# A change to a kernel

A Trainium2 kernel in raw Bass. Each change is traced through the code before it is run; then its result is given, and at the end why.

## The inputs

The reference program's inputs, by name, type and shape:

~~~text
x: float32 [4, 256, 256]
ctx_2048: float32 [4, 256, 256]
g_xattn: float32 [2]
g_ffn: float32 [2]
L0_xattn_w: float32 [256]
L0_xattn_u: float32 [256]
L0_ffn_w_gate: float32 [1024, 256]
L0_ffn_w_up: float32 [1024, 256]
L0_ffn_w_down: float32 [256, 1024]
L1_xattn_Wq: float32 [256, 256]
L1_xattn_Wk: float32 [256, 256]
L1_xattn_Wv: float32 [256, 256]
L1_ffn_gate_w: float32 [64, 256]
L1_ffn_gu_w: float32 [64, 128, 256]
L1_ffn_dp_w: float32 [64, 256, 64]
L1_ffn_sh_gate_w: float32 [64, 256]
L1_ffn_sh_up_w: float32 [64, 256]
L1_ffn_sh_down_w: float32 [256, 64]
L1_ffn_sh_gate1_w: float32 [1, 256]
~~~

## The kernel

This version passes the check below. Parts that the changes do not touch are left out, as marked.

~~~python
from contextlib import ExitStack
import numpy as np
import concourse.bass as bass
from concourse import mybir
F32 = mybir.dt.float32
F16 = mybir.dt.float16
BF16 = mybir.dt.bfloat16
I32 = mybir.dt.int32
ALU = mybir.AluOpType
ACT = mybir.ActivationFunctionType
AX = mybir.AxisListType
P = 128
B, S, D = 4, 256, 256
NT = B * S
TT = NT // P
HT = TT // 2
HALF = NT // 2
DK = D // P
INNER = 1024
KI = INNER // P
HEADS, HD = 32, 8
GROUPS = HEADS // 4
E, EI = 64, 64
# ... lines 24 to 36 left out
UNSCALE = 1.0 / (ACT_SCALE * W_SCALE)
ROUTING_SCALE = 2.0 ** -6
DOWN_UNSCALE = 1.0 / (ACT_SCALE * W_SCALE * ROUTING_SCALE * W_SCALE)
def bass_flamingo(nc, x_in, ctxT_in, wkv_in, g_in, ffn_in, proj_in, gate_in, gu_in, dp_in,
                  identf_in, identh_in, routing, out):
    with ExitStack() as stack:
        def sb(name, shape, dt=F32):
            return stack.enter_context(nc.sbuf_tensor(name, shape, dt))
        def sem(name):
            return stack.enter_context(nc.semaphore(name))
# ... lines 47 to 56 left out
        magic = sb("magic", [P, 4])
# ... lines 58 to 67 left out
        KT = sb("KT", [P, GROUPS, NT], F16)
# ... lines 69 to 78 left out
        ss = sb("ss", [P, HT * HEADS])
# ... lines 80 to 123 left out
        regO = sb("regO", [P, 6144])
        fst = [cut(regO, 2048 * i, 2048) for i in range(3)]
        oT = cut(regO, 0, 4096).rearrange("p (b g n) -> p b g n", b=2, g=GROUPS)
        QT = cut(regO, 4096, 2048).bitcast(F16).rearrange("p (g t) -> p g t", g=GROUPS)
# ... lines 128 to 133 left out
        rws = sb("rws", [P, 4])
# ... lines 135 to 150 left out
        def bank(i, n=1):
            return ps[:, 512 * i:512 * (i + n)]
        ld_x = [sem(f"ld_x{i}") for i in range(2)]
# ... lines 154 to 167 left out
        xn_ready = sem("xn_ready")
        xn_turned = sem("xn_turned")
        kT_ready = sem("kT_ready")
        abs_done = sem("abs_done")
# ... lines 172 to 177 stand in the diff
        exp_done = sem("exp_done")
        den_ready = sem("den_ready")
        recip_ready = sem("recip_ready")
        y_ready = sem("y_ready")
# ... lines 182 to 204 left out
        sq_read = sem("sq_read")
# ... lines 206 to 209 left out
        qk_ready = sem("qk_ready")
        hH_ready = sem("hH_ready")
        hL_ready = sem("hL_ready")
# ... lines 213 to 250 left out
        EARLY = 3
        SPLIT_AT = {e: e - EARLY if e < PAIRS else e + 4 for e in range(EARLY, ENTRIES)}
        SPLIT_IN = {c: e for e, c in SPLIT_AT.items()}
# ... lines 254 to 315 stand in the diff
            (24, "B"): [("norm", 11)], (24, "C"): [("turn", 11)], (25, "A"): [("low_halves", 11)],
            (25, "B"): [("logits", 1)], (26, "A"): [("weigh", 1)], (27, "A"): [("turn_weights", 1)],
        }
# ... lines 319 to 330 left out
        def _(sp):
            sp.dma_start(x[:, 0:HT, :], x_rows[:, 0:HT, :]).then_inc(ld_x[0], 16)
# ... lines 333 to 337 left out
            for i in range(3):
                sp.dma_start(fst[i], ffn_in[:, i, :]).then_inc(ld_ffn[i], 16)
            sp.dma_start(proj[:, :, :], proj_in).then_inc(ld_proj, 16)
            sp.dma_start(gate[:, :, :], gate_in).then_inc(ld_proj, 16)
            sp.dma_start(x[:, HT:TT, :], x_rows[:, HT:TT, :]).then_inc(ld_x[1], 16)
            def load_entry(e):
# ... lines 344 to 347 left out
                if p == SHARED:
                    to = mst[:, e % NS, 0:2 * DK * P].rearrange("p (b n) -> p b n", n=P)
                    of = gu_in[:, p, :].rearrange("p (b n) -> p b n", n=P)[:, :, 0:EI]
                    for i in range(2):
                        rows = slice(i * EI, (i + 1) * EI)
                        sp.dma_start(to[:, :, rows], of).then_inc(ld_pair[e % NS], 16)
                        sp.dma_start(mst[rows, e % NS, 2 * DK * P:PW], dp_in[0:EI, p, :]).then_inc(ld_pair[e % NS], 16)
# ... lines 355 to 369 left out
            sp.wait_ge(y_turned, TT)
# ... lines 371 to 388 left out
        def _(act):
            done = [0]
            def post(ins):
                done[0] += 1
                ins.then_inc(a_ord, 1)
            def settle():
                act.wait_ge(a_ord, done[0])
            event = [0]
            def first_root(n):
                e = event[0]
                event[0] += 1
                act.wait_ge(var_ready, e + 1)
                post(nc.scalar.activation(lnv[:, 0:n], ve[:, e % 2, 0:n], ACT.Ln))
                settle()
                nc.scalar.activation(root[:, e % 2, 0:n], lnv[:, 0:n], ACT.Exp, scale=-0.5).then_inc(root_ready, 1)
# ... lines 404 to 411 stand in the diff
                                     accum_out=asum[:, m:m + 1]).then_inc(abs_done, 1)
# ... lines 413 to 427 stand in the diff
                pairs = ((("A2", -1.0, nwkv[:, 0, s:s + 1]), ("E2", 1.0, wkv[:, 0, s:s + 1])),
                         (("A", -1.0, wkv[:, 1, s:s + 1]), ("E", 1.0, nwkv[:, 1, s:s + 1])))
                for i in range(2):
                    act.wait_ge(scan_done, c + 1)
                    if c < 2 or i == 0:
                        for n, sign, b in pairs[i]:
                            post(nc.scalar.activation(wk[n][:, s, :], gap, ACT.Relu, bias=b, scale=sign))
                        settle()
                        for n, sign, b in pairs[i]:
                            nc.scalar.activation(wk[n][:, s, :], wk[n][:, s, :], ACT.Exp, scale=-1.0).then_inc(exp_done, 1)
                    else:
                        act.wait_ge(clamp_done, 2 * (c - 2) + 2)
                        for n, sign, b in pairs[i]:
                            nc.scalar.activation(wk[n][:, s, :], wk[n][:, s, :], ACT.Exp, scale=-sign).then_inc(exp_done, 1)
            def reciprocal_guess(c):
                s = c % 2
                act.wait_ge(den_ready, c + 1)
                post(nc.scalar.activation(wk["A"][:, s, :], wk["EV"][:, s, :], ACT.Ln))
                settle()
                nc.scalar.activation(wk["A"][:, s, :], wk["A"][:, s, :], ACT.Exp, scale=-1.0).then_inc(recip_ready, 1)
            def project(n, src):
                j, t = n % HT, row_tile(n)
                act.wait_ge(proj_done, n + 1)
                if n >= HT:
                    act.wait_ge(repL, n - HT + 1)
                post(nc.scalar.activation(kc[:, j, :], src[:, 0:D], ACT.Copy, scale=UNSCALE))
                if n >= 2:
                    act.wait_ge(sq_read, n - 1)
                nc.scalar.activation(sq[:, n % 2, :], src[:, 0:D], ACT.Square, scale=UNSCALE).then_inc(sq_ready, 1)
                if of_keys(n):
                    post(nc.scalar.activation(vaug[:, t, :, 0:HD],
                                              src[:, D:2 * D].rearrange("p (h d) -> p h d", h=HEADS),
                                              ACT.Copy, scale=UNSCALE))
                settle()
                act.wait_ge(sq_ready, n + 1)
                nc.scalar.nop().then_inc(proj_read, 1)
            def split(n):
                act.wait_ge(kn_ready, n + 1)
                if n >= 2:
                    act.wait_ge(rep_turned, n - 1)
                dst = rep[:, n % 2, :, 0:4:2, :] if of_keys(n) else rep[:, n % 2, :, 0:2, :]
                src = kc[:, n % HT, :].rearrange("p (h d) -> p h d", h=HEADS).unsqueeze(2).broadcast_to([P, HEADS, 2, HD])
# ... lines 470 to 476 stand in the diff
                a, b = NORM_TILES[q]
                act.wait_ge(xn_turned, q + 1)
                for k in range(DK):
                    nc.scalar.copy(hH[:, k, a * P:b * P], bank(b0 + k)[:, 0:(b - a) * P]).then_inc(hH_ready, 1)
            def tokens_to_integers(h):
                for j in range(HT):
                    t = h * HT + j
                    act.wait_ge(qs_ready, h + 1)
                    nc.scalar.activation(xn[:, t, :], xn[:, t, :], ACT.Identity,
                                         bias=magic[:, 0:1], scale=rqs[:, t:t + 1]).then_inc(xz_ready, 1)
            def turned_integers(h, b0):
                act.wait_ge(xn_turned, FFN_NORMS[h] + 1)
                if h == 1:
                    act.wait_ge(up_done, HT)
                for k in range(DK):
                    nc.scalar.activation(xq[:, k, :], bank(b0 + k), ACT.Identity, bias=magic[:, 1:2]).then_inc(xq_ready, 1)
            def keys_before_steps(h, b0):
                act.wait_ge(xn_turned, STEP_NORMS[h] + 1)
# ... lines 495 to 498 left out
            def ffn_silu(t):
                act.wait_ge(gate_done, t + 1)
                if t >= 1:
                    act.wait_ge(hp_done, t)
                nc.scalar.activation(fsg, bank(2, 2), ACT.Silu, scale=sgs[:, t:t + 1]).then_inc(silu_done, 1)
            def wide_silu(t, i):
# ... lines 505 to 508 left out
                nc.scalar.activation(cut(fsg, 512 * i, 512), bank((4, 7)[i]), ACT.Silu,
                                     scale=sgs[:, t:t + 1]).then_inc(wsilu_done, 1)
            def ffn_scale(t):
# ... lines 512 to 514 left out
                nc.scalar.activation(fz, fhp[:, t % 2, :], ACT.Identity, bias=magic[:, 0:1],
                                     scale=rhs[:, t:t + 1]).then_inc(hz_ready, 1)
            def ffn_turned(t, b0):
                act.wait_ge(hz_turned, t + 1)
                if t >= 2:
                    act.wait_ge(down_done, t - 1)
                if t == HT + 1:
                    act.wait_ge(WT_stored, 16)
                nc.scalar.activation(hq[:, t % 2, :, :], bank(b0, 2).rearrange("p (k t) -> p k t", k=KI), ACT.Identity,
                                     bias=magic[:, 1:2]).then_inc(hq_ready, 1)
            def probabilities(u, b0):
# ... lines 526 to 530 left out
                nc.scalar.activation(Ex[u % NE], bank(b0, 2).rearrange("p (j n) -> p j n", j=2),
                                     ACT.Exp, scale=float(HD) ** -0.5).then_inc(prob_ready, 1)
            def weights_high(e):
# ... lines 534 to 536 left out
                nc.scalar.activation(mwH[e % NW], mst[:, e % NS, :], ACT.Copy, scale=W_SCALE).then_inc(mwH_ready, 1)
            def exp_logits(h):
# ... lines 539 to 541 left out
                nc.scalar.activation(ez[:, :], LG[:, :, E], ACT.Exp, scale=-1.0).then_inc(ex_ready, 1)
            def turned_weights(h, b):
# ... lines 544 to 546 left out
                nc.scalar.activation(WT[0:E + 1, :], bank(b)[0:E + 1, :], ACT.Copy,
                                     scale=ROUTING_SCALE).then_inc(WT_ready, 1)
# ... lines 549 to 554 left out
            nc.scalar.activation(ctxH[:, :, :], ctxT[:, :, :], ACT.Copy, scale=ACT_SCALE).then_inc(splitH, 1)
            keys_before_steps(0, 0)
            act.wait_ge(wkv_negated, 1)
            exponentials(0)
            exponentials(1)
# ... lines 560 to 565 left out
            nc.scalar.activation(projH[:, :, :], proj[:, :, :], ACT.Copy, scale=W_SCALE).then_inc(splitH, 1)
            nc.scalar.activation(gateH[:, :, :], gate[:, :, :], ACT.Copy, scale=W_SCALE).then_inc(splitH, 1)
            to_integers(0)
            to_integers(1)
# ... lines 570 to 610 stand in the diff
                for name, i in BESIDE.get(n, ()):
                    if name == "project":
                        project(i, bank(6 + i % 2))
# ... lines 614 to 620 stand in the diff
                        if i in STEP_NORMS:
                            keys_before_steps(1, 6)
                        elif i in FFN_NORMS:
                            turned_integers(1, 6)
                        else:
                            high_halves(i, 6)
                    elif name == "exponentials":
                        exponentials(i)
                    elif name == "quotient":
                        reciprocal_guess(i)
                    elif name == "integers":
                        tokens_to_integers(i)
# ... lines 633 to 638 stand in the diff
            exp_logits(0)
            nc.scalar.preload_act_table(ACT.Silu)
            def beside(c, place):
                for name, i in SIDE.get((c, place), ()):
                    if name == "wide_a":
                        wide_silu(i, 0)
                    elif name == "wide_b":
                        wide_silu(i, 1)
                    elif name == "scale":
                        ffn_scale(i)
                    elif name == "hidden":
                        ffn_turned(i, 4)
                    elif name == "project":
                        project(i, bank(6 + i % 2))
                    elif name == "split":
                        split(i)
                    elif name == "turn_rows":
                        turned_rows(i, bank(6 + i % 2))
                    elif name == "turn":
                        high_halves(i, 6)
# ... lines 659 to 664 left out
            def experts_silu(c):
# ... lines 666 to 672 left out
                if c in BY_TANH:
                    nc.scalar.activation(sgm[:, c % 2, :], bank(gate_bank(c)), ACT.Tanh,
                                         scale=0.5 * UNSCALE).then_inc(esilu_done, 1)
                else:
                    nc.scalar.activation(sgm[:, c % 2, :], bank(gate_bank(c)), ACT.Silu,
                                         scale=UNSCALE).then_inc(esilu_done, 1)
# ... lines 679 to 701 left out
        def _(dve):
            done = [0]
            def post(ins):
                done[0] += 1
                ins.then_inc(v_ord, 1)
            def settle():
                dve.wait_ge(v_ord, done[0])
# ... lines 709 to 713 left out
            def root_begin(src, n, mul, eps):
                e = begun[0]
                begun[0] += 1
                V.tensor_scalar(ve[:, e % 2, 0:n], src, mul, eps, ALU.mult, ALU.add).then_inc(var_ready, 1)
            def root_end(n, gain):
                e = ended[0]
                ended[0] += 1
                v, r = ve[:, e % 2, 0:n], root[:, e % 2, 0:n]
                dve.wait_ge(var_ready, e + 1)
                dve.wait_ge(root_ready, e + 1)
                link(V.tensor_tensor(newt[:, 0:n], v, r, ALU.mult))
                link(V.tensor_tensor(newt[:, 0:n], newt[:, 0:n], r, ALU.mult))
                link(V.tensor_scalar(newt[:, 0:n], newt[:, 0:n], -0.5 * gain, 1.5 * gain, ALU.mult, ALU.add))
                link(V.tensor_tensor(rstd[:, 0:n], newt[:, 0:n], r, ALU.mult))
# ... lines 728 to 736 left out
            def stats(q):
# ... lines 738 to 746 left out
            def norm(q):
# ... lines 748 to 753 left out
                if q in FORMER:
                    dve.wait_ge(xn_turned, FORMER[q] + 1)
# ... lines 756 to 767 left out
            def running_max(c):
# ... lines 769 to 781 left out
                V.tensor_scalar(W["A"], W["GAP"], u, 0.0, ALU.add, ALU.min).then_inc(clamp_done, 1)
                V.tensor_scalar(W["E"], W["GAP"], u, 0.0, ALU.add, ALU.max).then_inc(clamp_done, 1)
            def sums_a(c):
# ... lines 785 to 790 left out
            def sums_b(c):
# ... lines 792 to 797 left out
                post(V.tensor_tensor(W["GAP"], W["A"], Z["Pn"][:, :, 0:S], ALU.mult))
                post(V.tensor_tensor(W["A2"], W["E"], v, ALU.mult))
                settle()
            def sums_c(c):
# ... lines 802 to 804 left out
            def quotient(c):
# ... lines 806 to 808 left out
                post(V.tensor_tensor(W["EV"], W["EV"], W["A"], ALU.mult))
                post(V.tensor_tensor(W["GAP"], W["GAP"], W["A"], ALU.mult))
                settle()
                V.scalar_tensor_tensor(YN[:, s, :], wk["EV"][:, s, :], -2.0, wk["GAP"][:, s, :],
                                       ALU.add, ALU.mult).then_inc(y_ready, 1)
            def weight_scales():
                dve.wait_ge(abs_summed, 1)
                link(V.tensor_scalar(ws[:, 0:3], bank(7)[:, 0:3], 1.0 / (INNER * D), Q_EPS, ALU.mult, ALU.add))
                post(V.tensor_scalar(wdt[:, :], ws[:, 2:3], tg[:, 1:2], None, ALU.mult))
                V.reciprocal(rws[:, 0:3], ws[:, 0:3]).then_inc(ws_ready, 1)
# ... lines 819 to 844 stand in the diff
                    by = rstd[:, (n - a) * HEADS:(n - a + 1) * HEADS]
                    V.tensor_tensor(head_rows, head_rows, by.unsqueeze(2).broadcast_to([P, HEADS, HD]),
                                    ALU.mult).then_inc(kn_ready, 1)
                dve.wait_ge(kn_ready, b)
            def split_low(n):
                dve.wait_ge(repH, n + 1)
                R = rep[:, n % 2]
                src = kc[:, n % HT, :].rearrange("p (h d) -> p h d", h=HEADS).unsqueeze(2).broadcast_to([P, HEADS, 2, HD])
                hi, lo = (R[:, :, 0:4:2, :], R[:, :, 1:4:2, :]) if of_keys(n) else (R[:, :, 0:2, :], R[:, :, 2:4, :])
# ... lines 854 to 860 stand in the diff
                a, b = NORM_TILES[q]
                for k in range(DK):
                    dve.wait_ge(hH_ready, halves_before(q) + k + 1)
                    V.tensor_tensor(hL[:, k, a * P:b * P], bank(b0 + k)[:, 0:(b - a) * P], hH[:, k, a * P:b * P],
                                    ALU.subtract).then_inc(hL_ready, 1)
            def add_y(h, b0):
# ... lines 867 to 872 left out
            def token_scales(h):
                settle()
# ... lines 875 to 877 left out
                post(V.tensor_scalar(sus[:, hs], qs[:, hs], ws[:, 1:2], None, ALU.mult))
                post(V.tensor_scalar(sgs[:, hs], qs[:, hs], ws[:, 0:1], None, ALU.mult))
                V.reciprocal(rqs[:, hs], qs[:, hs]).then_inc(qs_ready, 1)
                settle()
# ... lines 882 to 887 left out
            def ffn_inner(t):
                dve.wait_ge(silu_done, t + 1)
                dve.wait_ge(up_done, t + 1)
                if t >= 2:
                    dve.wait_ge(hz_ready, t - 1)
                V.scalar_tensor_tensor(fhp[:, t % 2, :], bank(4, 2), sus[:, t:t + 1], fsg, ALU.mult, ALU.mult).then_inc(hp_done, 1)
                dve.wait_ge(hp_done, t + 1)
                hidden_scale(t)
# ... lines 896 to 907 left out
            def ffn_residual(t):
                dve.wait_ge(down_done, t + 1)
                V.scalar_tensor_tensor(x[:, t, :], bank(6)[:, 0:D], so[:, t:t + 1], x[:, t, :],
                                       ALU.mult, ALU.add).then_inc(x2_done, 1)
                dve.wait_ge(x2_done, t + 1)
# ... lines 913 to 917 left out
            def heads_out(t, b0):
# ... lines 919 to 967 left out
            dve.wait_ge(ld_x[0], 16)
# ... lines 969 to 971 left out
            post(V.tensor_scalar(ntg[:, :], tg[:, :], -1.0, None, ALU.mult))
            post(V.tensor_scalar(tgd[:, :], tg[:, 3:4], DOWN_UNSCALE, None, ALU.mult))
# ... lines 974 to 977 left out
            running_max(0)
            running_max(1)
            for c in range(2):
                sums_a(c)
                sums_b(c)
                sums_c(c)
            weight_scales()
            quotient(0)
            quotient(1)
            add_y(0, 0)
            stats(1)
            low_part(1, projL, projH, proj, W_SCALE)
            norm(1)
            token_scales(0)
# ... lines 992 to 1034 stand in the diff
                for name, i in BESIDE.get(n, ()):
                    if name == "project":
                        row_sums(i)
                    elif name == "stats":
                        stats(i)
# ... lines 1040 to 1046 stand in the diff
                        turned_rows(i, bank(6 + i % 2))
                    elif name == "running_max":
                        running_max(i)
                    elif name == "exponentials":
                        clamps(i)
                    elif name == "sums_a":
                        sums_a(i)
                    elif name == "sums_b":
                        sums_b(i)
                    elif name == "sums_c":
                        sums_c(i)
                    elif name == "quotient":
                        quotient(i)
                    elif name == "heads_out":
                        heads_out(i, 6)
                    elif name == "add_y":
                        add_y(1, 6)
                    elif name == "integers":
                        token_scales(i)
                    elif name == "turn" and i in SPLIT_NORMS:
# ... lines 1067 to 1070 left out
            stats(7)
            weights_low(0)
            norm(7)
            weights_low(1)
            low_halves(7, 6)
# ... lines 1076 to 1078 left out
            def beside(c, place):
                for name, i in SIDE.get((c, place), ()):
                    if name == "inner_a":
                        wide_inner(i, 0)
                    elif name == "inner_b":
                        wide_inner(i, 1)
                    elif name == "residual":
                        ffn_residual(i)
                    elif name == "row_sums":
                        row_sums(i)
                    elif name == "stats":
                        stats(i)
# ... lines 1091 to 1097 stand in the diff
                        split_low(i)
                    elif name == "values":
                        heads_sum(i, 6)
                    elif name == "heads_out":
                        heads_out(i, 6)
# ... lines 1103 to 1111 left out
            def experts_product(c):
                dve.wait_ge(esilu_done, c + 1)
                rows = sgm[:, c % 2, :]
                if c in BY_TANH:
                    V.scalar_tensor_tensor(rows, rows, 1.0, bank(gate_bank(c)), ALU.add, ALU.mult).then_inc(ea_done, 1)
                    dve.wait_ge(ea_done, 1 + BY_TANH.index(c))
                dve.wait_ge(eup_done, c + 1)
                V.tensor_tensor(rows, bank(gate_bank(c) + 1), rows, ALU.mult).then_inc(et_done, 1)
            def experts_weighted(c):
# ... lines 1121 to 1125 left out
                rows = inter[:, c % 2, :]
# ... lines 1127 to 1129 left out
                else:
                    V.tensor_tensor(rows, route[:, c % NR, :], sgm[:, c % 2, :], ALU.mult).then_inc(inter_ready, 1)
# ... lines 1132 to 1155 left out
        def _(pe):
# ... lines 1157 to 1162 left out
            def turn_norm(q, b0):
                a, b = NORM_TILES[q]
                for k in range(DK):
                    if q in FFN_NORMS:
                        take(b0 + k, (xq_ready, DK * FFN_NORMS.index(q) + k + 1))
                    elif q in STEP_NORMS:
                        take(b0 + k, (kT_ready, DK * STEP_NORMS.index(q) + k + 1))
                    else:
                        take(b0 + k, (hL_ready, halves_before(q) + k + 1))
                for t in range(a, b):
                    if q in FFN_NORMS:
                        pe.wait_ge(xz_ready, t + 1)
                    else:
                        pe.wait_ge(xn_ready, normed_rows(q) + t - a + 1)
                    for k in range(DK):
                        mm = T.transpose(bank(b0 + k)[:, (t - a) * P:(t - a + 1) * P], xn[:, t, k * P:(k + 1) * P], identf[:, :])
                mm.then_inc(xn_turned, 1)
# ... lines 1180 to 1186 left out
            def project(n, b):
                t = row_tile(n)
                take(b, (proj_read, n + 1))
                if of_keys(n):
# ... lines 1191 to 1197 stand in the diff
                           lambda k: projH[:, k, cols], lambda k: projL[:, k, cols]).then_inc(proj_done, 1)
            def turn_rows(n, b):
                take(b, (qk_ready, n + 1))
                pe.wait_ge(repL, n + 1)
                for g in range(GROUPS):
                    mm = T.transpose(bank(b).bitcast(F16)[:, g * P:(g + 1) * P],
                                     rep[:, n % 2, 4 * g:4 * g + 4, :, :], identh[:, :])
                mm.then_inc(rep_turned, 1)
# ... lines 1206 to 1238 left out
            def turn_hidden(t, b0):
                for b in (b0, b0 + 1):
                    take(b, (hq_ready, t + 1))
                pe.wait_ge(hz_ready, t + 1)
                for k in range(KI):
                    mm = T.transpose(bank(b0 + k // 4)[:, (k % 4) * P:(k % 4 + 1) * P], fz[:, k * P:(k + 1) * P], identf[:, :])
                mm.then_inc(hz_turned, 1)
            def narrow(t):
                take(6, (x2_done, t + 1))
                pe.wait_ge(hq_ready, t + 1)
                pe.wait_ge(fw_ready, 3)
                for k in range(KI):
                    mm = T.matmul(bank(6)[:, 0:D], hq[:, t % 2, k, :], fwd[:, k, :], start=(k == 0), stop=(k == KI - 1))
# ... lines 1252 to 1258 stand in the diff
                    for jj in range(2):
                        r = 32 * (2 * jp + jj)
                        mm = T.matmul(bank(b0 + jj)[:, mt * S:(mt + 1) * S],
                                      KT[r:r + 32, g, b * S + mt * P:b * S + (mt + 1) * P],
                                      QT[r:r + 32, g, (b % 2) * S:(b % 2 + 1) * S], start=True, stop=True)
# ... lines 1264 to 1275 left out
            def heads_out(t, b0):
# ... lines 1277 to 1283 left out
            def logits(h):
                take(7, (LG_ready, h + 1))
                pe.wait_ge(hL_ready, halves_before((7, 11)[h]) + DK)
# ... lines 1287 to 1303 left out
            turn_norm(0, 0)
# ... lines 1305 to 1309 left out
            project(0, 0)
            project(1, 1)
            turn_norm(1, 2)
            pe.wait_ge(fw_ready, 1)
            pe.wait_ge(xq_ready, DK)
            gate_product(0)
            pe.wait_ge(fw_ready, 2)
            up_product(0)
            gate_product(1)
# ... lines 1319 to 1341 stand in the diff
                if n >= 1:
                    weighted_values(n - 1, 4 + (n - 1) % 2)
                for name, i in BESIDE.get(n, ()):
                    if name == "project":
                        project(i, 6 + i % 2)
                    elif name == "turn_rows":
                        turn_rows(i, 6 + i % 2)
                    elif name == "turn":
                        turn_norm(i, 6)
                    elif name == "heads_out":
                        heads_out(i, 6)
                    elif name == "add_y":
                        turn_y(1, 6)
# ... lines 1355 to 1360 stand in the diff
                for name, i in SIDE.get((c, place), ()):
                    if name == "turn_weights":
                        turn_weights(i)
                    elif name == "wide_a":
                        wide_products(i, 0)
                    elif name == "wide_b":
                        wide_products(i, 1)
                    elif name == "project":
                        project(i, 6 + i % 2)
                    elif name == "hidden":
                        turn_hidden(i, 4)
                    elif name == "narrow":
                        narrow(i)
                    elif name == "turn":
                        turn_norm(i, 6)
                    elif name == "turn_rows":
                        turn_rows(i, 6 + i % 2)
# ... lines 1378 to 1385 left out
            def experts_in(c, i):
# ... lines 1387 to 1390 left out
                if i == 0:
                    pe.wait_ge(mwH_ready, ENTRY[c] + 1)
                    pe.wait_ge(mwL_ready, ENTRY[c] + 1)
                    if h >= 1:
                        pe.wait_ge(hL_ready, halves_before(11) + DK)
# ... lines 1396 to 1402 left out
            def shared_in(dst, s, i):
                n = 0
                for k in range(DK):
                    for w, a in ((mwH, hH), (mwH, hL), (mwL, hH)):
                        for half in range(2):
                            rows = slice(half * EI, (half + 1) * EI)
# ... lines 1409 to 1413 left out
            def shared_out(c, s):
                for k in range(DK):
                    at = slice(2 * DK * P + k * P, 2 * DK * P + (k + 1) * P)
                    for n, (w, a) in enumerate(((mwH, inH), (mwH, inL), (mwL, inH))):
                        for half in range(2):
                            rows = slice(half * EI, (half + 1) * EI)
# ... lines 1420 to 1466 left out
def kernel(x, ctx_2048, g_xattn, g_ffn, L0_xattn_w, L0_xattn_u, L0_ffn_w_gate, L0_ffn_w_up, L0_ffn_w_down,
# ... lines 1468 to 1471 left out
    A = np.asarray
    def rows(a):
        a = A(a)
        return a.reshape(-1, P, a.shape[-1]).transpose(1, 0, 2)
# ... lines 1476 to 1510 left out
~~~

## The check

Each version is built for the chip and then run in the instruction-level simulator with its race detector on. The run must end, and the outputs must be finite and agree with the reference within bounds. A version can fail by a data race, a semaphore race, a deadlock, NaN or inf, wrong values, a read of memory that it has not written, or a refusal by the build. The simulator fills memory that was never written with NaN and refuses most reads of bytes that still belong to an earlier tile.

## Change 1, to the kernel above

~~~diff
--- before.py
+++ after.py
@@ -172,6 +172,7 @@
         abs_summed = sem("abs_summed")
         ws_ready = sem("ws_ready")
         fz_ready = sem("fz_ready")
+        fcut = sem("fcut")
         fw_ready = sem("fw_ready")
         scan_done = sem("scan_done")
         clamp_done = sem("clamp_done")
@@ -254,62 +255,58 @@
         LOAD_IN = {}
         for e in range(NS + EARLY, ENTRIES):
             LOAD_IN[SPLIT_AT[e - NS] + 3] = e
-        NORM_TILES = [(0, 4), (0, 4), (0, 2), (2, 4), (4, 8), (0, 2), (4, 8), (2, 4), (4, 6), (6, 8), (4, 6), (6, 8)]
-        FORMER = {1: 0, 2: 1, 3: 1, 5: 2, 6: 4, 7: 3, 8: 6, 9: 6, 10: 8, 11: 9}
-        STEP_NORMS = (0, 4)
+        NORM_TILES = [(0, 4), (0, 4), (0, 2), (4, 8), (2, 4), (0, 2), (4, 8), (2, 4), (4, 6), (6, 8), (4, 6), (6, 8)]
+        FORMER = {1: 0, 2: 1, 4: 1, 5: 2, 6: 3, 7: 4, 8: 6, 9: 6, 10: 8, 11: 9}
+        STEP_NORMS = (0, 3)
         FFN_NORMS = (1, 6)
-        SPLIT_NORMS = (2, 3, 5, 7, 8, 9, 10, 11)
+        SPLIT_NORMS = (2, 4, 5, 7, 8, 9, 10, 11)
         BITS_FROM = 8
         def normed_rows(q):
             return sum(b - a for i, (a, b) in enumerate(NORM_TILES[:q]) if i not in FFN_NORMS)
         def halves_before(q):
             return DK * SPLIT_NORMS.index(q)
-        NROWS = 2 * TT
-        ROW_RUNS = [(0, 4), (4, 6), (6, 8), (8, 12), (12, 14), (14, 16)]
-        BITS_RUN = 3
+        BITS_RUN = 4
         def row_tile(n):
-            return n % HT + HT * (n // TT)
+            return 2 * (n // 4) + n % 2
         def of_keys(n):
-            return n % TT < HT
+            return n % 4 < 2
         NG = B * GROUPS
         NGH = NG // 2
         BESIDE = {
-            0: [("project", 6), ("project", 7), ("stats", 4)], 1: [("norm", 4), ("rows", 2)],
-            2: [("split", 6), ("split", 7), ("turn", 4)],
-            3: [("turn_rows", 6), ("turn_rows", 7), ("running_max", 2)],
-            4: [("running_max", 3), ("exponentials", 2)], 5: [("sums_a", 2), ("exponentials", 3)], 6: [("sums_b", 2)],
-            7: [("sums_c", 2), ("sums_a", 3)], 8: [("sums_b", 3)], 9: [("sums_c", 3), ("quotient", 2)],
-            10: [("quotient", 3), ("heads_out", 0)], 11: [("heads_out", 1), ("add_y", 1)],
-            12: [("stats", 5), ("stats", 6)], 13: [("norm", 5), ("norm", 6)], 14: [("turn", 5), ("integers", 1)],
-            15: [("turn", 6)],
+            0: [("stats", 4), ("turn", 3)], 1: [("project", 4), ("project", 5), ("norm", 4)], 2: [("rows", 2), ("turn", 4)],
+            3: [("split", 4), ("split", 5), ("project", 6), ("project", 7), ("running_max", 2)],
+            4: [("turn_rows", 4), ("turn_rows", 5), ("rows", 3)],
+            5: [("split", 6), ("split", 7), ("running_max", 3), ("exponentials", 2)],
+            6: [("turn_rows", 6), ("turn_rows", 7), ("exponentials", 3)], 7: [("sums_a", 2)], 8: [("sums_b", 2)],
+            9: [("sums_c", 2), ("sums_a", 3)], 10: [("sums_b", 3), ("heads_out", 0)], 11: [("sums_c", 3), ("quotient", 2)],
+            12: [("quotient", 3), ("heads_out", 1)], 13: [("add_y", 1), ("stats", 5)],
+            14: [("stats", 6), ("norm", 5), ("norm", 6)], 15: [("turn", 5), ("integers", 1)],
         }
         SIDE = {
             (0, "A"): [("turn_weights", 0), ("wide_a", 4)], (0, "B"): [("wide_b", 4), ("inner_a", 4)],
             (1, "A"): [("inner_b", 4), ("scale", 4)], (1, "B"): [("project", 8)],
             (1, "C"): [("hidden", 4), ("row_sums", 8)],
             (2, "A"): [("narrow", 4), ("residual", 4), ("wide_a", 5)], (2, "B"): [("wide_b", 5), ("inner_a", 5)],
-            (3, "A"): [("inner_b", 5), ("scale", 5)], (3, "B"): [("project", 9), ("project", 10)],
-            (3, "C"): [("hidden", 5), ("row_sums", 9), ("row_sums", 10)],
-            (4, "A"): [("narrow", 5), ("residual", 5), ("wide_a", 6)], (4, "B"): [("wide_b", 6), ("inner_a", 6)],
-            (4, "C"): [("stats", 8)],
-            (5, "A"): [("inner_b", 6), ("scale", 6)], (5, "B"): [("project", 11), ("norm", 8)],
-            (5, "C"): [("hidden", 6), ("row_sums", 11)],
+            (3, "A"): [("inner_b", 5), ("scale", 5)], (3, "B"): [("project", 9)],
+            (3, "C"): [("hidden", 5), ("row_sums", 9), ("rows", 4)],
+            (4, "A"): [("narrow", 5), ("residual", 5), ("wide_a", 6)],
+            (4, "B"): [("wide_b", 6), ("inner_a", 6), ("split", 8)], (4, "C"): [("stats", 8), ("split_low", 8)],
+            (5, "A"): [("inner_b", 6), ("scale", 6)], (5, "B"): [("norm", 8), ("turn_rows", 8), ("split", 9)],
+            (5, "C"): [("hidden", 6), ("split_low", 9)],
             (6, "A"): [("narrow", 6), ("residual", 6), ("wide_a", 7)], (6, "B"): [("wide_b", 7), ("inner_a", 7)],
-            (6, "C"): [("rows", 3)],
-            (7, "A"): [("inner_b", 7), ("scale", 7)], (7, "B"): [("turn", 8), ("split", 8)],
-            (7, "C"): [("hidden", 7), ("low_halves", 8), ("split_low", 8)],
-            (8, "A"): [("narrow", 7), ("residual", 7), ("split", 9)],
-            (8, "B"): [("project", 12), ("project", 13), ("split_low", 9)],
-            (8, "C"): [("turn_rows", 8), ("turn_rows", 9), ("row_sums", 12), ("row_sums", 13), ("stats", 9)],
-            (9, "A"): [("split", 10), ("split", 11), ("rows", 4)],
-            (9, "B"): [("split_low", 10), ("split_low", 11), ("norm", 9)],
+            (7, "A"): [("inner_b", 7), ("scale", 7)], (7, "B"): [("turn", 8)],
+            (7, "C"): [("hidden", 7), ("low_halves", 8)],
+            (8, "A"): [("narrow", 7), ("residual", 7), ("turn_rows", 9)], (8, "B"): [("project", 10), ("project", 11)],
+            (8, "C"): [("row_sums", 10), ("row_sums", 11), ("rows", 5)],
+            (9, "A"): [("split", 10), ("split", 11)], (9, "B"): [("split_low", 10), ("split_low", 11), ("stats", 9)],
             (9, "C"): [("turn_rows", 10), ("turn_rows", 11)],
-            (10, "A"): [("split", 12), ("split", 13), ("turn", 9)],
-            (10, "B"): [("split_low", 12), ("split_low", 13), ("low_halves", 9)],
-            (10, "C"): [("turn_rows", 12), ("turn_rows", 13)],
-            (11, "A"): [("project", 14)], (11, "B"): [("project", 15)], (11, "C"): [("row_sums", 14), ("row_sums", 15)],
-            (12, "B"): [("rows", 5)], (13, "A"): [("split", 14), ("split", 15)],
-            (13, "B"): [("split_low", 14), ("split_low", 15)], (13, "C"): [("turn_rows", 14), ("turn_rows", 15)],
+            (10, "A"): [("norm", 9), ("project", 12), ("project", 13)], (10, "B"): [("row_sums", 12), ("row_sums", 13), ("turn", 9)],
+            (10, "C"): [("low_halves", 9)],
+            (11, "B"): [("rows", 6)], (11, "C"): [("split", 12), ("split", 13)],
+            (12, "A"): [("split_low", 12), ("split_low", 13), ("turn_rows", 12), ("turn_rows", 13)],
+            (12, "B"): [("project", 14), ("project", 15)], (12, "C"): [("row_sums", 14), ("row_sums", 15)],
+            (13, "A"): [("rows", 7)], (13, "B"): [("split", 14), ("split", 15)],
+            (13, "C"): [("split_low", 14), ("split_low", 15)], (14, "A"): [("turn_rows", 14), ("turn_rows", 15)],
             (18, "A"): [("heads_out", 4)], (19, "A"): [("heads_out", 5)], (19, "C"): [("stats", 10)],
             (20, "B"): [("norm", 10)], (21, "B"): [("turn", 10), ("low_halves", 10)],
             (23, "A"): [("heads_out", 6)], (23, "C"): [("heads_out", 7)], (24, "A"): [("stats", 11)],
@@ -404,8 +401,8 @@
                 act.wait_ge(root_ready, e + 1)
             def norm_root(q):
                 first_root(NORM_TILES[q][1] - NORM_TILES[q][0])
-            def rows_root(r):
-                first_root((ROW_RUNS[r][1] - ROW_RUNS[r][0]) * HEADS)
+            def rows_root():
+                first_root(2 * HEADS)
             def abs_sum(m):
                 act.wait_ge(ld_ffn[m], 16)
                 nc.scalar.activation(fhp[:, :, :], fst[m].rearrange("p (b n) -> p b n", b=2), ACT.Abs,
@@ -413,15 +410,12 @@
                 act.wait_ge(abs_done, m + 1)
             def to_integers(m):
                 act.wait_ge(ws_ready, 1)
-                if m == 0:
-                    nc.scalar.activation(fst[m], fst[m], ACT.Identity, bias=magic[:, 0:1],
-                                         scale=rws[:, m:m + 1]).then_inc(fz_ready, 1)
-                else:
-                    post(nc.scalar.activation(fst[m], fst[m], ACT.Identity, bias=magic[:, 0:1], scale=rws[:, m:m + 1]))
+                nc.scalar.activation(fst[m], fst[m], ACT.Identity, bias=magic[:, 0:1],
+                                     scale=rws[:, m:m + 1]).then_inc(fz_ready, 1)
             def clamp_from_below(m):
-                settle()
+                act.wait_ge(fz_ready, m + 1)
                 nc.scalar.activation(fw[:, 2048 * m:2048 * (m + 1)], fst[m], ACT.Relu,
-                                     bias=magic[:, 2:3]).then_inc(fz_ready, 1)
+                                     bias=magic[:, 2:3]).then_inc(fcut, 1)
             def exponentials(c):
                 s = c % 2
                 gap = wk["GAP"][:, s, :]
@@ -470,7 +464,7 @@
                 nc.scalar.copy(dst, src).then_inc(repH, 1)
             def turned_rows(n, src):
                 act.wait_ge(rep_turned, n + 1)
-                dst, t = (KT, row_tile(n)) if of_keys(n) else (QT, n % HT)
+                dst, t = (KT, row_tile(n)) if of_keys(n) else (QT, row_tile(n) % HT)
                 nc.scalar.copy(dst[:, :, t * P:(t + 1) * P],
                                src.bitcast(F16).rearrange("p (g t) -> p g t", g=GROUPS)).then_inc(qk_ready, 1)
             def high_halves(q, b0):
@@ -570,41 +564,35 @@
             to_integers(2)
             norm_root(1)
             clamp_from_below(1)
-            clamp_from_below(2)
+            project(0, bank(0))
+            nc.scalar.preload_act_table(ACT.Silu)
             tokens_to_integers(0)
             turned_integers(0, 2)
-            nc.scalar.preload_act_table(ACT.Silu)
             ffn_silu(0)
-            project(0, bank(0))
+            project(1, bank(1))
             ffn_silu(1)
             ffn_scale(0)
+            ffn_silu(2)
             ffn_turned(0, 6)
-            project(1, bank(1))
-            ffn_silu(2)
             ffn_scale(1)
-            ffn_turned(1, 6)
-            project(2, bank(0))
             ffn_silu(3)
             nc.scalar.preload_act_table_set(EXP_LN)
+            ffn_turned(1, 6)
+            rows_root()
             norm_root(2)
+            split(0)
+            split(1)
             ffn_scale(2)
             ffn_turned(2, 6)
-            project(3, bank(1))
-            rows_root(0)
+            high_halves(2, 0)
             ffn_scale(3)
+            project(2, bank(2))
+            project(3, bank(3))
             ffn_turned(3, 6)
-            high_halves(2, 0)
-            split(0)
-            split(1)
-            project(4, bank(2))
-            project(5, bank(3))
             norm_root(3)
-            rows_root(1)
+            rows_root()
             split(2)
             split(3)
-            high_halves(3, 6)
-            split(4)
-            split(5)
             for n in range(NGH):
                 for u in (2 * n, 2 * n + 1):
                     probabilities(u, 2 * (u % 2))
@@ -614,7 +602,7 @@
                     elif name == "norm":
                         norm_root(i)
                     elif name == "rows":
-                        rows_root(i)
+                        rows_root()
                     elif name == "split":
                         split(i)
                     elif name == "turn":
@@ -633,6 +621,7 @@
             act.wait_ge(y_turned, TT)
             weights_high(0)
             weights_high(1)
+            turned_integers(1, 4)
             norm_root(7)
             weights_high(2)
             high_halves(7, 6)
@@ -819,26 +808,29 @@
             def ternary_weights(m):
                 w = fw[:, 2048 * m:2048 * (m + 1)]
                 dve.wait_ge(fz_ready, m + 1)
-                if m == 0:
+                if m != 1:
                     link(V.tensor_scalar(w, fst[m], -MAGIC, 1.0, ALU.add, ALU.min))
                     V.tensor_scalar(w, w, -1.0, None, ALU.max).then_inc(fw_ready, 1)
                 else:
+                    dve.wait_ge(fcut, 1)
                     V.tensor_scalar(w, w, 2.0, -1.0, ALU.min, ALU.add).then_inc(fw_ready, 1)
             def row_sums(n):
                 j = n % HT
                 dve.wait_ge(sq_ready, n + 1)
                 V.tensor_reduce(ss[:, j * HEADS:(j + 1) * HEADS], sq[:, n % 2, :].rearrange("p (h d) -> p h d", h=HEADS),
                                 AX.X, ALU.add).then_inc(sq_read, 1)
-            def rows(r):
-                a, b = ROW_RUNS[r]
-                width = (b - a) * HEADS
-                src = ss[:, (a % HT) * HEADS:(a % HT) * HEADS + width]
-                dve.wait_ge(sq_read, b)
+            def rows_begin(r):
+                width = 2 * HEADS
+                src = ss[:, (r % 2) * width:(r % 2 + 1) * width]
+                dve.wait_ge(sq_read, 2 * r + 2)
                 if r < BITS_RUN:
                     root_begin(src, width, 1.0 / HD, RMS_EPS)
-                    root_end(width, 1.0)
                 else:
                     bits_root(src, width, 1.0 / HD, RMS_EPS, 1.0)
+            def rows_end(r):
+                a, b = 2 * r, 2 * r + 2
+                if r < BITS_RUN:
+                    root_end(2 * HEADS, 1.0)
                 dve.wait_ge(proj_read, b)
                 for n in range(a, b):
                     head_rows = kc[:, n % HT, :].rearrange("p (h d) -> p h d", h=HEADS)
@@ -854,7 +846,7 @@
                 V.tensor_tensor(lo, src, hi, ALU.subtract).then_inc(repL, 1)
             def turned_rows(n, src):
                 dve.wait_ge(rep_turned, n + 1)
-                dst, t = (KT, row_tile(n)) if of_keys(n) else (QT, n % HT)
+                dst, t = (KT, row_tile(n)) if of_keys(n) else (QT, row_tile(n) % HT)
                 V.tensor_copy(dst[:, :, t * P:(t + 1) * P],
                               src.bitcast(F16).rearrange("p (g t) -> p g t", g=GROUPS)).then_inc(qk_ready, 1)
             def low_halves(q, b0):
@@ -992,43 +984,38 @@
             low_part(2, gateL, gateH, gate, W_SCALE)
             ternary_weights(0)
             ternary_weights(1)
+            ffn_inner(0)
             ternary_weights(2)
-            ffn_inner(0)
             row_sums(0)
             ffn_inner(1)
             ffn_residual(0)
             row_sums(1)
             ffn_inner(2)
             ffn_residual(1)
+            rows_begin(0)
             stats(2)
-            row_sums(2)
+            rows_end(0)
             ffn_inner(3)
             norm(2)
-            ffn_residual(2)
-            row_sums(3)
-            rows(0)
-            low_halves(2, 0)
             split_low(0)
             split_low(1)
-            ffn_residual(3)
+            ffn_residual(2)
+            dve.wait_ge(ld_x[1], 16)
             stats(3)
+            low_halves(2, 0)
             turned_rows(0, bank(4))
             turned_rows(1, bank(5))
-            row_sums(4)
-            row_sums(5)
+            row_sums(2)
+            row_sums(3)
+            rows_begin(1)
             norm(3)
-            rows(1)
+            rows_end(1)
+            ffn_residual(3)
             split_low(2)
             split_low(3)
-            low_halves(3, 6)
+            dve.wait_ge(fw_ready, 3)
             turned_rows(2, bank(4))
             turned_rows(3, bank(5))
-            split_low(4)
-            split_low(5)
-            dve.wait_ge(fw_ready, 3)
-            turned_rows(4, bank(4))
-            turned_rows(5, bank(5))
-            dve.wait_ge(ld_x[1], 16)
             for n in range(NGH):
                 if n >= 1:
                     heads_sum(n - 1, 4 + (n - 1) % 2)
@@ -1040,7 +1027,8 @@
                     elif name == "norm":
                         norm(i)
                     elif name == "rows":
-                        rows(i)
+                        rows_begin(i)
+                        rows_end(i)
                     elif name == "split":
                         split_low(i)
                     elif name == "turn_rows":
@@ -1091,7 +1079,8 @@
                     elif name == "norm":
                         norm(i)
                     elif name == "rows":
-                        rows(i)
+                        rows_begin(i)
+                        rows_end(i)
                     elif name == "low_halves":
                         low_halves(i, 6)
                     elif name == "split_low":
@@ -1191,7 +1180,7 @@
                     pe.wait_ge(splitL, 2)
                     H, L, cols, width = ctxH, ctxL, slice(D, 3 * D), 2 * D
                 else:
-                    pe.wait_ge(hL_ready, halves_before((2, 3, 8, 9)[t // 2]) + DK)
+                    pe.wait_ge(hL_ready, halves_before((2, 4, 8, 9)[t // 2]) + DK)
                     H, L, cols, width = hH, hL, slice(0, D), D
                 three_pass(bank(b)[:, 0:width],
                            lambda k: H[:, k, t * P:(t + 1) * P], lambda k: L[:, k, t * P:(t + 1) * P],
@@ -1252,7 +1241,7 @@
                 mm.then_inc(down_done, 1)
             def scores(u, b0):
                 b, g, jp = u // 16, (u // 2) % GROUPS, u % 2
-                pe.wait_ge(qk_ready, TT * (b // 2) + HT + 2 * (b % 2 + 1))
+                pe.wait_ge(qk_ready, 4 * (b + 1))
                 for jj in range(2):
                     take(b0 + jj, (prob_ready, u + 1))
                 for mt in range(2):
@@ -1319,23 +1308,19 @@
             for t in range(HT):
                 if t + 1 < HT:
                     up_product(t + 1)
-                if t >= 1:
-                    narrow(t - 1)
                 if t + 2 < HT:
                     gate_product(t + 2)
-                if t in (1, 2):
-                    project(t + 1, t - 1)
+                turn_hidden(t, 6)
+                if t == 2:
+                    turn_norm(2, 0)
+                    turn_rows(0, 4)
                 elif t == 3:
-                    turn_norm(2, 0)
-                turn_hidden(t, 6)
-            project(4, 2)
-            project(5, 3)
-            narrow(HT - 1)
-            turn_rows(0, 4)
+                    project(2, 2)
+                    project(3, 3)
+                narrow(t)
             turn_rows(1, 5)
-            turn_norm(3, 6)
-            for n in range(2, 6):
-                turn_rows(n, 4 + n % 2)
+            turn_rows(2, 4)
+            turn_rows(3, 5)
             for n in range(NGH):
                 scores(2 * n, 0)
                 scores(2 * n + 1, 2)
@@ -1355,6 +1340,7 @@
             weighted_values(NGH - 1, 4 + (NGH - 1) % 2)
             heads_out(2, 0)
             heads_out(3, 2)
+            turn_norm(6, 4)
             turn_norm(7, 6)
             logits(0)
             def beside(c, place):
~~~

### Trace

1. The hunks in order.
 - New semaphore `fcut`.
 - `NORM_TILES`, `FORMER`, `STEP_NORMS` and `SPLIT_NORMS` exchange norms 3 and 4. `BITS_RUN` becomes 4, and `row_tile`/`of_keys` get a new n-to-tile map.
 - `BESIDE` and `SIDE` are rescheduled.
 - ACT: `rows_root` has fixed width, every `to_integers` increments `fz_ready`, the clamp increments `fcut`, the QT index becomes `row_tile(n) % HT`, and the prologue is reordered. `turned_integers(1, 4)` moves behind the loop.
 - DVE: `ternary_weights(2)` takes the unclamped path, `rows` splits into begin and end, and the prologue is reordered.
 - PE: new `hL_ready` and `qk_ready` waits, new prologue, `turn_norm(6, 4)` behind the loop.

2. Weights. `to_integers(0..2)` brings `fz_ready` to 3. `clamp_from_below(1)` waits for 2 before reading `fst[1]`, and `ternary_weights(1)` waits for 2 and for `fcut` 1 before rewriting `w`. Does m=2 still need its clamp? `if m != 1` sends it through the add/min and max pair that m=0 uses, which reads `fst[2]` after `fz_ready` 3. The removed `settle()` guarded `fst[1]` and `fst[2]`; the new waits cover both reads.

3. QT occupies regO 4096..6144, exactly `fst[2]`. The first QT write is now n=2, since n=0 and 1 are keys. `dve.wait_ge(fw_ready, 3)` stands before `turned_rows(2, bank(4))`, and increment 3 is the last op of `ternary_weights(2)`. The `oT` overlay of `fst[0..1]` comes later still, and the clamp's read is covered through `fcut`. Closed.

4. The map. n=0,1 are keys of tiles 0,1; n=2,3 are queries of 0,1; n=4,5 are keys of 2,3; n=10,11 are queries of 4,5; n=14,15 are queries of 6,7. All 16 are covered. Batch b owns tiles 2b and 2b+1, that is n=4b..4b+3, which matches `4 * (b + 1)`. Query waits: t//2 = 0,1,2,3 picks norms 2,4,8,9, whose tiles are (0,2),(2,4),(4,6),(6,8). QT for n=10 lands in tile 0, last read by batch 0 scores, which PE issued earlier; the TensorE page says matmuls complete in program order, and `rep_turned` follows them.

5. Ring buffers. `kc` slot n%4 is reused at n+4 behind `act.wait_ge(repL, n - HT + 1)`. `ss` for r=1 reads columns 64..127, the slots of n=2,3. For `rep`, `split(n)` waits for `rep_turned` n-1: split 9 needs 8 (given in BESIDE 6), split 11 needs 10 (`turn_rows` 9 at 8A), split 12 needs 11 (9C), and split 14 needs 13 (12A). All are earlier.

6. Root events must pair between ACT and DVE. DVE begins rows0, stats2 and ends rows0, norm2; ACT runs `rows_root()`, `norm_root(2)`. Next DVE begins stats3, rows1 and ends in that order; ACT has `norm_root(3)`, `rows_root()`. The loop then gives 4, rows2, rows3, 5, 6 on both. At most two are open, so the e%2 slots of `ve` and `root` hold. Rows 4..7 take `bits_root`, and `BITS_RUN` is 4. Widths 64 and 64 agree.

7. Does the prologue deadlock?
 - ACT's early `project(0)` needs only PE's project and the splits, which precede it.
 - `ffn_silu(2)` needs gate 2 at t=0 and `hp_done` 2. PE's `gate_product(2)` precedes `turn_hidden(0, 6)`, which waits for `hz_ready` 1.
 - `narrow(0)` needs `hq_ready` 1 and `fw_ready` 3; DVE supplies the latter right after `ffn_inner(0)`.
 - `ffn_silu(3)` needs gate 3, behind `narrow(0)`, and `hp_done` 3, behind `ffn_residual(0)`. Both are supplied before `ffn_turned(1, 6)`.
 - `rows_root()` needs `rows_begin(0)`, behind `ffn_residual(1)`, behind `narrow(1)`, which needs `hq_ready` 2, already issued by ACT.

8. Further on, PE at t=2 turns norm 2 into banks 0 and 1, released by `proj_read` 1 and 2. `turn_rows(0, 4)` takes bank 4 after `ffn_inner(3)`, issued before `split_low(0)`. `project(2, 2)` takes bank 2 after silu 4 and waits for `hL_ready` 2; DVE reaches `low_halves(2, 0)` with no wait on ACT beyond `high_halves(2, 0)`. DVE's `turned_rows(1)` waits for PE behind `narrow(3)`, whose `hq_ready` 4 ACT gives before `norm_root(3)`. No cycle.

9. `stats(3)` now covers tiles 4..7. The line `dve.wait_ge(ld_x[1], 16)` moved ahead of it, so the second half of x has landed.

10. Loop: turn 3 (bank 6) at n=0, project 4,5 at 1, turn 4 at 2, project 6,7 at 3, rows 3 at 4, split 6,7 at 5, rows turned at 6. Scores n=8 needs `qk_ready` 8, present two trips earlier. `sums_c(2)` still precedes `sums_a(3)`, and `stats(5)` follows both early `heads_out` calls.

11. `xn` reuse: norm 6 overwrites tiles 4..7 after `FORMER[6]` = 3, norm 7 overwrites 2..3 after 4, and norm 4 after 1. PE's turns run 0,1,2,3,4,5,6,7,8,9,10,11, so `xn_turned` values match. `normed_rows(3)` is 6, and DVE's norm order agrees.

12. Late FFN turn: banks 4 and 5 last held weighted values 14 and 15, taken through `take`; `turned_integers(1, 4)` reads banks 4 and 5 and gives `xq_ready` 3 and 4, the release noted by `turn_norm`. ACT waits there on PE, and PE on DVE work ahead of `stats(7)`; `weights_low` lies after it. `tokens_to_integers(1)` is issued at n=15, earlier. No cycle on the printed lines; `heads_sum(15)` is unprinted.

13. SIDE: `hL_ready` for norm 9 comes at 10C and project 14 at 12B. Rows 10,11 are turned at 9C, before old batch 2's 10C; rows 14,15 move from 13C to 14A, with `heads_out(4)` at 18A. The places where later scores are generated are left out, so that margin is only likely.

14. Forecast: no fault was found. The riskiest new access is the QT write over `fst[2]`, closed by `dve.wait_ge(fw_ready, 3)`. Remaining doubt lies in unprinted aliases and in the batch 3 score schedule. The version is expected to pass.

Verdict before the run: it passes the check (chance of passing: 80 in 100).

### Result

The version passed the check.

## Why change 1 passed

A near version produced NaN or inf:

~~~text
NonfiniteError: regO has 1491 nan elements, 18.20068359375%
~~~

From that version to this one:

~~~diff
--- before.py
+++ after.py
@@ -303,6 +303,9 @@
             (10, "A"): [("norm", 9), ("project", 12), ("project", 13)], (10, "B"): [("row_sums", 12), ("row_sums", 13), ("turn", 9)],
             (10, "C"): [("low_halves", 9)],
-            (11, "B"): [("rows", 6)], (11, "C"): [("project", 15), ("split", 12), ("split", 13)],
-            (12, "A"): [("split_low", 12), ("split_low", 13), ("turn_rows", 12)],
+            (11, "B"): [("rows", 6)], (11, "C"): [("split", 12), ("split", 13)],
+            (12, "A"): [("split_low", 12), ("split_low", 13), ("turn_rows", 12), ("turn_rows", 13)],
+            (12, "B"): [("project", 14), ("project", 15)], (12, "C"): [("row_sums", 14), ("row_sums", 15)],
+            (13, "A"): [("rows", 7)], (13, "B"): [("split", 14), ("split", 15)],
+            (13, "C"): [("split_low", 14), ("split_low", 15)], (14, "A"): [("turn_rows", 14), ("turn_rows", 15)],
             (18, "A"): [("heads_out", 4)], (19, "A"): [("heads_out", 5)], (19, "C"): [("stats", 10)],
             (20, "B"): [("norm", 10)], (21, "B"): [("turn", 10), ("low_halves", 10)],
@@ -462,5 +465,5 @@
             def turned_rows(n, src):
                 act.wait_ge(rep_turned, n + 1)
-                dst, t = (KT, row_tile(n)) if of_keys(n) else (QT, n % HT)
+                dst, t = (KT, row_tile(n)) if of_keys(n) else (QT, row_tile(n) % HT)
                 nc.scalar.copy(dst[:, :, t * P:(t + 1) * P],
                                src.bitcast(F16).rearrange("p (g t) -> p g t", g=GROUPS)).then_inc(qk_ready, 1)
@@ -619,4 +622,5 @@
             weights_high(0)
             weights_high(1)
+            turned_integers(1, 4)
             norm_root(7)
             weights_high(2)
@@ -843,5 +847,5 @@
             def turned_rows(n, src):
                 dve.wait_ge(rep_turned, n + 1)
-                dst, t = (KT, row_tile(n)) if of_keys(n) else (QT, n % HT)
+                dst, t = (KT, row_tile(n)) if of_keys(n) else (QT, row_tile(n) % HT)
                 V.tensor_copy(dst[:, :, t * P:(t + 1) * P],
                               src.bitcast(F16).rearrange("p (g t) -> p g t", g=GROUPS)).then_inc(qk_ready, 1)
~~~

The place most easily broken is the query destination after the tile map changed. Queries are now n = 2, 3, 6, 7, 10, 11, 14, 15. `row_tile(n) % HT` sends them to QT tiles 0, 1, 2, 3, 0, 1, 2, 3. `scores` reads `QT[r:r + 32, g, (b % 2) * S:(b % 2 + 1) * S]`: tiles 0 and 1 for even batches, 2 and 3 for odd ones.

The near version kept `n % HT`, which gives 2, 3 for every pair, so tiles 0 and 1 were never written as QT. Its first scores wait, `4 * (b + 1)` = 4, is still met, because `qk_ready` counts turns and not destinations. PE then reads the bytes of `fst[2]`, which QT overlays at regO 4096, as F16. One such operand is 32 × 256 = 8192 elements, and 1491 / 8192 is the message's 18.20068359375 %. The message names only regO, so the read by `scores` is likely the one. Prologue rows n = 2, 3 go through the DVE copy, which makes that line the first cause. The ACT copy has the same index for the SIDE rows; alone it is not run.

The deciding rule comes from the code: writer and reader must use one tile map. In the original map queries were n = 4..7 and 12..15, where `n % HT` was right.

The trace in hindsight. The forecast was right. Step 4 decided it: it listed ten of the 16 n and stated that all are covered, stated which tiles each batch owns and followed n=10 to QT tile 0, which holds only with `row_tile(n) % HT`. Step 3 correctly found that QT overlays `fst[2]`, the bytes behind the near version's NaN. Steps 8 and 12 rest on `take`, and step 12 on the unprinted `heads_sum(15)`; step 13 calls the later score margin "only likely". The pass settles these for the simulated run, including step 14's doubt over unprinted aliases and batch 3. It shows nothing about a chip.

To carry over. When a change renumbers which n belongs to which tile, recompute every destination index derived from n and compare it with the reader's slice. A semaphore that counts writes cannot show that they landed in the tiles being read.
